# A change to a kernel

A Trainium2 kernel in raw Bass. Each change is traced through the code before it is run; then its result is given, and at the end why.

## The inputs

From the reference program:

~~~python
kernel_name = 'mk_metaformer_d1_conv_nchw256_r2_1e14a9'
~~~

The reference program's inputs, by name, type and shape:

~~~text
x: float32 [32, 128, 56, 56]
L0_conv_w: float32 [128, 128, 3, 3]
L0_conv_b: float32 [128]
L0_conv_gamma: float32 [128]
L0_conv_beta: float32 [128]
L0_ffn_attention_mask: float32 [8, 1, 1, 2048]
L0_ffn_wr: float32 [128, 1]
L0_ffn_br: float32 [1]
L0_ffn_w1: float32 [128, 512]
L0_ffn_b1: float32 [512]
L0_ffn_w2: float32 [512, 128]
L0_ffn_b2: float32 [128]
~~~

## The kernel

This version passes the check below. Parts that the changes do not touch are left out, as marked.

~~~python
import numpy as np
import concourse.bass as bass
from concourse import mybir
from contextlib import ExitStack
C = 128
SIDE = 56
TOK = SIDE * SIDE
ROWS = 8
T = ROWS * SIDE
NCH = TOK // T
TAPS = 9
PAD = SIDE + 2
TILE = 112
NT = TOK // TILE
TPG = T // TILE
HID = 512
# ... lines 17 to 22 stand in the diff
SUB = C // CAND
SLEN = TOK // SUB
ROUNDS = 8
MR_ROWS, MR_COLS = 98, 32
EPS = 1e-5
# ... lines 28 to 35 stand in the diff
    t[:, K_ID:K_ID + C] = p == q
    t[:, K_CEN:K_CEN + C] = (p == q) - 1.0 / C
    t[:, K_CAND:K_CAND + CAND - 1] = p % CAND == q[:, 1:CAND]
    t[:, K_STRI:K_STRI + C] = p < q
# ... lines 40 to 46 stand in the diff
TRANSPOSE_AT = [1, 3, 4, 5, 9, 10, 11]
VAR_AT = 11
STAT_AT = 23
NORM_AT = [31, 39, 51, 54, 63, 72, 74]
# ... lines 51 to 54 left out
SCAN_AT = 68
OUT_AT = [25, 28, 31, 34, 38, 44, 49]
GATE_OUT_AT = 17
ROWS_AT = 24
# ... lines 59 to 65 stand in the diff
    x_v = x_in.rearrange("b c h w -> (b c) (h w)")
# ... lines 67 to 72 stand in the diff
            return ctx.enter_context(nc.sbuf_tensor(name, shape, dt))
        def sem(name):
# ... lines 75 to 83 stand in the diff
        w2_c = sb("w2_c", [C, NB, C], f32)
        b1c = sb("b1c", [C, NB], f32)
        cols = sb("cols", [C, 8], f32)
        cb_c, gamma_c, beta_c, b2_c, wr_c, br_c = (cols[:, i:i + 1] for i in range(6))
        wsel_h = sb("wsel_h", [C, 2 * COLS], f16)
        wsel_l = sb("wsel_l", [C, 2 * COLS], f16)
        wr_s = sb("wr_s", [C, 1], f32)
        norms = sb("norms", [C, 2], f32)
        roots = sb("roots", [C, 2], f32)
        up = sb("up", [C, 2], f32)
        undo = sb("undo", [C, 2], f32)
        sm = sb("sm", [C, 32], f32)
        (bound, abs_sum, bn_ve, bn_r, mean_y, bias_d) = (sm[:, i:i + 1] for i in range(6))
        half = sm[:, 6:8]
# ... lines 98 to 103 stand in the diff
        neg_b = sb("neg_b", [C, 1], f32)
        cand0 = sb("cand0", [C, 1], f32)
        alpha = sb("alpha", [C, 1], f32)
# ... lines 107 to 129 stand in the diff
        rm = sb("rm", [TILE, 2, NT], f32)
# ... lines 131 to 141 stand in the diff
        cnt_c = sb("cnt_c", [C, 1], f16)
        cand_sel = sb("cand_sel", [C, CAND - 1], f16)
# ... lines 144 to 156 stand in the diff
        squares_ready = sem("squares_ready")
        squares_summed = sem("squares_summed")
        bound_ready = sem("bound_ready")
        bound_rooted = sem("bound_rooted")
        cw_centred = sem("cw_centred")
        abs_summed = sem("abs_summed")
        cw_signed = sem("cw_signed")
        cw_transposed = sem("cw_transposed")
        tables_ready = sem("tables_ready")
        var_bn_ready = sem("var_bn_ready")
# ... lines 167 to 181 stand in the diff
        x1_ready = sem("x1_ready")
        transposed = sem("transposed")
        stats_taken = sem("stats_taken")
        stat_step = sem("stat_step")
# ... lines 186 to 213 left out
        gate_in = [sem(f"gate_in{part}") for part in range(2)]
# ... lines 215 to 221 left out
        def wait_count(eng, semaphore, value):
            if not (isinstance(value, int) and value <= 0):
                eng.wait_ge(semaphore, value)
        def pairs(eng, body, first, last, lo, hi):
            for n in range(lo, first):
                body(n, n % 2)
            turns = (last - first) // 2
            with eng.Fori(0, turns) as k:
                body(k * 2 + first, first % 2)
# ... lines 231 to 236 stand in the diff
            return not is_int(n) or low <= n < high
        def cut(t, c, size=T):
            return t[:, c * size:(c + 1) * size]
        LOW_PART_AT = [p + 1 for p in NORM_AT]
        def due(table, shift, n, b, pos):
            steps = [table] if is_int(table) else table
# ... lines 243 to 247 left out
        def done(table, shift, n, pos):
            steps = [table] if is_int(table) else table
            if is_int(n):
                return sum((m - shift) * POS + p < n * POS + pos for m in range(n_img) for p in steps)
# ... lines 252 to 266 stand in the diff
                sp.dma_start(cols[:, i:i + 1], p.rearrange("(c a) -> c a", a=1)).then_inc(params_in, 16)
            sp.dma_start(wr_c, wr_in).then_inc(params_in, 16)
            sp.dma_start(br_c, br_in.rearrange("(a n) -> a n", a=1).to_broadcast([C, 1])).then_inc(params_in, 16)
# ... lines 270 to 294 stand in the diff
                sp.dma_start(out_v[bass.ds(n * C, C), PART[part]], yo[b][:, PART[part]]).then_inc(out_saved[b], 16)
            def phase2(n, b):
                if has(n + 2, 2):
                    sp.wait_ge(base_ready, n * NCH + HALF)
                    load_x(n + 2, b, 0)
                    load_y(n + 2, b, 0)
                if has(n - 1):
                    sp.wait_ge(gate_ready, n)
                    sp.dma_start(g_dram[bass.ds(n - 1, 1), :].rearrange("a (r t) -> (a r) t", t=MR_COLS),
                                 mk[:, 5, :]).then_inc(gate_saved, 16)
                if has(n + 1):
                    sp.wait_ge(rms_ready, n + 2)
# ... lines 307 to 309 left out
                if has(n):
                    sp.wait_ge(w_taken, n + 1)
                    for part in range(2):
                        count = min(NQ, NCH - part * NQ)
                        sp.dma_start(w_dram[bass.ds(n, 1), part * NQ * T:(part * NQ + count) * T]
                                     .rearrange("a (c t) -> (a c) t", t=T),
                                     wrow[part:part + (count - 1) * COLS + 1:COLS, :]).then_inc(w_saved, 16)
                    sp.wait_ge(w_saved, (n + 1) * 32)
# ... lines 318 to 320 left out
                    sp.dma_start(wk[:, :], w_n.rearrange("a (r t) -> (a r) t", t=MR_COLS)).then_inc(w_mask_in, 16)
                if has(n + 2, 2):
                    sp.wait_ge(base_ready, (n + 1) * NCH)
                    load_x(n + 2, b, 1)
                    load_y(n + 2, b, 1)
                if has(n - 1):
                    store(n - 1, 1 - b, 0)
                    store(n - 1, 1 - b, 1)
            pairs(sp, phase2, *P2, -2, n_img + 1)
            for b in range(2):
                sp.wait_ge(out_saved[b], 32 * (n_img // 2))
# ... lines 332 to 342 stand in the diff
                pool.wait_ge(relu_ready, n * NCH + c + 1)
                nc.gpsimd.tensor_tensor(cut(xb[b], c), cut(xb[b], c), zr[(b + c) % 2][:, :],
                                        ALU.add).then_inc(x1_ready, 1)
            def low_part(n, b, c):
                pool.wait_ge(th_ready, n * NCH + c + 1)
                nc.gpsimd.tensor_tensor(cut(tl, c), tr[(b + c) % 2][:, :], cut(th, c),
                                        ALU.subtract).then_inc(tl_ready, 1)
            def add_base(m, b, c):
# ... lines 351 to 353 left out
                nc.gpsimd.tensor_tensor(cut(yo[b], c), cut(yo[b], c), cut(base[b], c),
                                        ALU.add).then_inc(out_ready, 1)
            def phase2(n, b):
# ... lines 357 to 363 stand in the diff
                    for m, mb, c in due(LOW_PART_AT, 1, n, b, pos):
                        if has(m - 1):
                            pool.wait_ge(h_done, ((m - 1) * NCH + c + 1) * NB)
                            pool.wait_ge(w_done, m)
                        low_part(m, mb, c)
                    for m, mb, c in due([p + 1 for p in OUT_AT], -1, n, b, pos):
                        add_base(m, mb, c)
            pairs(pool, phase2, *P2, -2, n_img + 1)
# ... lines 372 to 410 stand in the diff
                    slot, j = divmod(pos, 2 * NB)
                    if j < NB and has(n):
                        g = n * NCH + slot
# ... lines 414 to 416 left out
                        nc.scalar.activation(hs[(b + slot) % 2][:, j, :], ps[:, H_BANK + j, 0:T],
                                             ACT.Gelu_apprx_tanh, bias=b1c[:, j:j + 1],
                                             scale=undo[:, 1:2]).then_inc(h_ready, 1)
# ... lines 420 to 432 left out
                    for m, mb, _ in due(GATE_OUT_AT, -1, n, b, pos):
# ... lines 434 to 436 left out
                        for part in range(2):
                            act.dma_start(gate_all[:, PART[part]], g_dram[bass.ds(m, 1), PART[part]]
                                          .to_broadcast([C, (HALF, NCH - HALF)[part] * T])).then_inc(gate_in[part], 16)
                    for m, mb, c in due(RELU_AT, 2, n, b, pos):
                        if c in (0, HALF):
                            act.wait_ge(xy_in[mb][c // HALF], (m - mb) * 16 + 32)
                        wait_count(act, x1_ready, m * NCH + c - 1)
                        nc.scalar.activation(zr[(mb + c) % 2][:, :], cut(y16[mb], c), ACT.Relu,
                                             bias=bn_t[:, :], scale=bn_s[:, :]).then_inc(relu_ready, 1)
                    for m, mb, c in due(LOW_PART_AT, 1, n, b, pos):
# ... lines 447 to 450 left out
                        nc.scalar.activation(cut(th, c), tr[(mb + c) % 2][:, :], ACT.Copy).then_inc(th_ready, 1)
            pairs(act, phase2, *P2, -2, n_img + 1)
        @block.vector
        def _(dve):
            done = [0]
            def link(ins):
                done[0] += 1
                ins.then_inc(prep, 1)
                dve.wait_ge(prep, done[0])
# ... lines 460 to 479 stand in the diff
            cw3 = cw.rearrange("o (i t) -> o i t", t=TAPS)
            cwc3 = cwc.rearrange("o (i t) -> o i t", t=TAPS)
            for t in range(TAPS):
# ... lines 483 to 505 stand in the diff
            V.memset(half, 0.5)
# ... lines 507 to 517 stand in the diff
            link(V.tensor_scalar(undo[:, :], undo[:, :], 1.0 / W_TOP, None, ALU.mult))
            link(V.reciprocal(up[:, :], undo[:, :]))
            V.tensor_scalar(undo[:, :], undo[:, :], 1.0 / T_SCALE, None, ALU.mult)
            V.tensor_scalar(w1_s[:, :], w1_f, up[:, 1:2], None, ALU.mult)
            link(V.tensor_scalar(wr_s[:, :], wr_c, up[:, 0:1], None, ALU.mult))
# ... lines 523 to 527 left out
            link(V.scalar_tensor_tensor(lo_c, br_c, -1.0, br_c, ALU.mult, ALU.max))
            link(V.tensor_tensor(bound, roots[:, 0:1], lo_c, ALU.add))
            link(V.tensor_scalar(bound.bitcast(i32), bound.bitcast(i32), 0x7F800000, None, ALU.bitwise_and))
            link(V.tensor_scalar(neg_b[:, :], bound, -2.0, None, ALU.mult))
            for r in range(ROUNDS):
                last = V.tensor_scalar(steps[:, r:r + 1], neg_b[:, :], -2.0 / CAND ** (r + 1), None, ALU.mult)
# ... lines 534 to 543 stand in the diff
            link(V.tensor_scalar(bn_ve, bn_mv[:, 1:2], alpha[:, :], alpha[:, :], ALU.mult, ALU.mult))
            V.tensor_scalar(bn_ve, bn_ve, EPS, None, ALU.add).then_inc(var_bn_ready, 1)
            link(V.tensor_tensor(bias_d, cb_c, mean_y, ALU.subtract))
            dve.wait_ge(bn_rooted, 1)
            link(V.tensor_tensor(bn_r, bn_r, gamma_c, ALU.mult))
            V.tensor_tensor(bn_s[:, :], bn_r, alpha[:, :], ALU.mult).then_inc(coef_ready, 1)
            V.scalar_tensor_tensor(bn_t[:, :], bias_d, bn_r, beta_c, ALU.mult, ALU.add).then_inc(coef_ready, 1)
            def tile_stats(m, c):
                dve.wait_ge(transposed, m * NCH + c + 1)
                for i in range(TPG):
                    last = V.bn_stats(st[:, c * TPG + i, :], ps[0:TILE, BC0 + c % 2, i * C:(i + 1) * C])
                last.then_inc(stats_taken, 1)
# ... lines 556 to 560 left out
            def token_variance(m):
# ... lines 562 to 567 left out
                V.tensor_scalar(ve_c, var_c, 1.0 / C / T_SCALE ** 2, EPS / T_SCALE ** 2, ALU.mult,
                                ALU.add).then_inc(var_ready, 1)
            def mean_over_std(m):
                dve.wait_ge(rstd_ready, m + 1)
                V.scalar_tensor_tensor(rm[:, 1, :], mean2, 0.5, rm[:, 0, :], ALU.mult, ALU.mult).then_inc(mr_ready, 1)
            def split_stats(m):
# ... lines 574 to 578 left out
                V.tensor_tensor(rms[:, 2, :, :], rrest[:, :, :], rms[:, 1, :, :], ALU.subtract).then_inc(rms_ready, 1)
            def scale_tokens(m, b, c):
# ... lines 581 to 583 left out
                V.tensor_tensor(ur[ring][:, :], cut(xb[b], c), ps[:, BC0, 0:T], ALU.mult).then_inc(u_ready, 1)
            def centre_tokens(m, b, c):
# ... lines 586 to 591 left out
                V.tensor_tensor(tr[ring][:, :], ur[ring][:, :], ps[:, BC1, 0:T], ALU.subtract).then_inc(t_ready, 1)
            def token_base(m, b, c):
# ... lines 594 to 598 left out
                V.scalar_tensor_tensor(cut(base[b], c), tr[ring][:, :], 1.0 / T_SCALE, cut(xb[b], c), ALU.mult,
                                       ALU.add).then_inc(base_ready, 1)
            def take_router(n):
# ... lines 602 to 604 left out
                V.tensor_scalar(wrow[:, :], ps[:, T_BANK, 0:T], undo[:, 0:1], br_c,
                                ALU.mult, ALU.add).then_inc(w_taken, 1)
            SEARCH_STEPS = 3 * ROUNDS - 1
            def count_above(n, r):
# ... lines 609 to 612 left out
                with nc.allow_low_precision(reason="integers up to SLEN"):
                    V.tensor_scalar(junk[:, :], wse[:, :], cand0[:, :] if r == 0 else cand_c, None, ALU.is_ge,
                                    ALU.add, accum_out=cnt_c[:, :]).then_inc(part_counts, 1)
            def choose(n, r):
                dve.wait_ge(counts_summed, n * ROUNDS + r + 1)
                V.tensor_scalar(reached[:, :], cnt_ps, float(TOP), None, ALU.is_ge, ALU.add,
                                accum_out=idx_c).then_inc(search_step, 1)
            def raise_end(n, r):
                dve.wait_ge(search_step, n * SEARCH_STEPS + 3 * r + 1)
                V.tensor_scalar(lo_c, idx_c, steps[:, r:r + 1], neg_b[:, :] if r == 0 else lo_c,
                                ALU.mult, ALU.add).then_inc(search_step, 1)
            def next_candidate(n, r):
                dve.wait_ge(search_step, n * SEARCH_STEPS + 3 * r + 2)
                if r + 1 < ROUNDS:
                    V.tensor_scalar(cand_c, lo_c, candc[:, r + 1:r + 2], None, ALU.add).then_inc(search_step, 1)
# ... lines 628 to 632 left out
            def find_ties(n):
# ... lines 634 to 639 left out
                V.tensor_reduce(rowe_c[R, :], ties, AX.X, ALU.add).then_inc(ties_ready, 1)
# ... lines 641 to 644 left out
            def gates(n):
# ... lines 646 to 653 left out
                V.tensor_tensor(gate, chosen, wk[:, :], ALU.mult).then_inc(gate_ready, 1)
            def apply_gate(m, b, c):
                g = m * NCH + c
                dve.wait_ge(gate_in[c // HALF], (m + 1) * 16)
                dve.wait_ge(y_taken, g + 1)
                V.tensor_tensor(cut(yo[b], c), cut(yo[b], c), cut(gate_all, c), ALU.mult).then_inc(gated, 1)
# ... lines 660 to 697 left out
                            find_ties(m)
            for n in range(-1, n_img + 1):
                phase2(n, n % 2)
# ... lines 701 to 742 stand in the diff
                wait_count(pe, t_ready if c % 2 else u_ready, done(NORM_AT, 1, n, pos))
                if c > 1:
                    pe.wait_ge(stats_taken, m * NCH + c - 1)
                for i in range(TPG):
                    lo = c * T + i * TILE
                    last = nc.tensor.transpose(ps[0:TILE, BC0 + c % 2, i * C:(i + 1) * C], xb[b][:, lo:lo + TILE], ident)
                last.then_inc(transposed, 1)
            def router(n, b, part):
# ... lines 751 to 754 left out
                for i, (w, t) in enumerate(((wsel_h, th), (wsel_h, tl), (wsel_l, th))):
                    for q, c in enumerate(chunks):
                        last = M(ps[q * COLS:(q + 1) * COLS, T_BANK, 0:T], w[:, COLS - part:2 * COLS - part], cut(t, c),
                                 start=part == 0 and i == 0, stop=c + NQ >= NCH and i == 2)
                if part == 1:
                    last.then_inc(w_done, 1)
            def rows_of_stats(m, n, pos):
                pe.wait_ge(mr_ready, m + 1)
                wait_count(pe, u_ready, done(NORM_AT, 1, n, pos))
                for q in range(2):
                    last = nc.tensor.transpose(ps[0:NT, BC0, q * C:q * C + TILE], rm[:, q, :],
                                               ident[0:TILE, 0:TILE])
                last.then_inc(stat_rows, 1)
            def spread_stats(m, b, c, n, pos):
# ... lines 769 to 772 left out
                wait_count(pe, stats_taken, done(TRANSPOSE_AT, 1, n, pos + 1))
                wait_count(pe, rms_ready, done(STAT_AT, 1, n, pos + 1))
                M(ps[:, BC0, 0:T], ones_b[0:PIECES, :], cut(rows[0:PIECES, :], c), start=True, stop=True).then_inc(bc_stats, 1)
                wait_count(pe, t_ready, g)
                M(ps[:, BC1, 0:T], ones_b[32:32 + PIECES, :], cut(rows[32:32 + PIECES, :], c), start=True, stop=True).then_inc(bc_stats, 1)
            def hidden(n, b, c, j):
# ... lines 779 to 782 left out
                bank = ps[:, H_BANK + j, 0:T]
# ... lines 784 to 786 left out
                M(bank, w1_l[:, blk], cut(th, c), start=False, stop=True).then_inc(h_done, 1)
            def output(n, b, c, j):
# ... lines 789 to 791 left out
                first, final = j == 0, j == NB - 1
                bank = ps[:, Y_BANK, 0:T]
                pe.wait_ge(h_ready, g * NB + j + 1)
                last = M(bank, w2_c[:, j, :], hs[(b + c) % 2][:, j, :], start=first, stop=final)
                if j == NB - 1:
                    last.then_inc(y_done, 1)
# ... lines 798 to 803 left out
            def transpose_ties(n):
# ... lines 805 to 808 left out
                M(off_ps, kt[R, K_STRI:K_STRI + MR_ROWS], rowe_c[R, :], start=False, stop=True).then_inc(ties_t, 1)
# ... lines 810 to 856 left out
~~~

## The check

Each version is built for the chip and then run in the instruction-level simulator with its race detector on. The run must end, and the outputs must be finite and agree with the reference within bounds. A version can fail by a data race, a semaphore race, a deadlock, NaN or inf, wrong values, a read of memory that it has not written, or a refusal by the build. The simulator fills memory that was never written with NaN and refuses most reads of bytes that still belong to an earlier tile.

## Change 1, to the kernel above

~~~diff
--- before.py
+++ after.py
@@ -17,6 +17,10 @@
 NB = HID // C
 TOP = max(1, int(0.5 * TOK)) - 1
 HALF = (NCH + 1) // 2
+PACK = 3072.0
+MEAN_FROM = 2
+MEAN_SLOT = 2
+V_RING = 3
 CAND = 16
 COLS = 32
 NQ = C // COLS
@@ -28,8 +32,8 @@
 PIECES = 3
 T_SCALE = 1024.0
 W_TOP = 2.0 ** 14
-K_ID, K_CEN, K_STRI, K_TRIU, K_ONES, K_CAND, K_CIDX, K_MHALF, K_END = (
-    0, 128, 256, 384, 416, 544, 560, 561, 561 + NT)
+K_ID, K_CEN, K_STRI, K_TRIU, K_ONES, K_CAND, K_CIDX, K_MHALF, K_MSEL, K_END = (
+    0, 128, 256, 384, 416, 544, 560, 561, 561 + NT, 561 + NT + 2 * COLS)
 def constants():
     t = np.zeros((C, K_END), np.float32)
     p, q = np.arange(C)[:, None], np.arange(C)[None, :]
@@ -40,7 +44,8 @@
     t[:, K_TRIU:K_TRIU + MR_COLS] = p <= q[:, :MR_COLS]
     t[:, K_ONES:K_ONES + C] = 1.0
     t[:, K_CIDX] = np.arange(C) % CAND
-    t[:, K_MHALF:K_END] = -0.5
+    t[:, K_MHALF:K_MSEL] = -0.5
+    t[:, K_MSEL + COLS] = 1.0 / C
     return t
 POS = 2 * NB * NCH
 RELU_AT = [9, 10, 21, 29, 34, 42, 50]
@@ -59,7 +64,8 @@
 def block_kernel(nc, consts, x_in, cw_in, cb_in, gamma_in, beta_in, wr_in, br_in, w1_in, b1_in,
                  w2_in, b2_in, out, n_img):
     f32, f32r = mybir.dt.float32, mybir.dt.float32r
-    bf16, f16, i32 = mybir.dt.bfloat16, mybir.dt.float16, mybir.dt.int32
+    bf16, f16, i32, i16 = mybir.dt.bfloat16, mybir.dt.float16, mybir.dt.int32, mybir.dt.int16
+    NP = n_img // 2
     ALU = mybir.AluOpType
     ACT = mybir.ActivationFunctionType
     AX = mybir.AxisListType
@@ -67,6 +73,7 @@
     out_v = out.rearrange("b c h w -> (b c) (h w)")
     y_dram = nc.dram_tensor("y_int", [n_img * C, TOK], f16).ap()
     g_dram = nc.dram_tensor("gate_row", [n_img, TOK], f32).ap()
+    m_dram = nc.dram_tensor("mean_row", [n_img, TOK], f32).ap()
     w_dram = nc.dram_tensor("w_row", [n_img, TOK], f32).ap()
     with ExitStack() as ctx:
         def sb(name, shape, dt):
@@ -75,9 +82,8 @@
             return ctx.enter_context(nc.semaphore(name))
         kt = sb("kt", [C, K_END], f32)
         ident = kt[:, K_ID:K_ID + C]
-        centre_r = sb("centre_r", [C, C], f32r)
         ones_b = sb("ones_b", [C, C], bf16)
-        cwT = sb("cwT", [C, TAPS, C], bf16)
+        cwT = sb("cwT", [C, TAPS, C], f32r)
         w1_h = sb("w1_h", [C, HID], f16)
         w1_l = sb("w1_l", [C, HID], f16)
         w1_s = sb("w1_s", [C, HID], f32)
@@ -98,6 +104,8 @@
         squares = sm[:, 8:10]
         wmean = sm[:, 16:16 + TAPS]
         bn_mv = sm[:, 26:28]
+        bn_early, bn_late, bn_apart = sm[:, 10:12], sm[:, 12:14], sm[:, 14:15]
+        EARLY = n_img - 2
         ident_b = sb("ident_b", [C, C], bf16)
         steps = sb("steps", [C, ROUNDS], f32)
         candc = sb("candc", [C, ROUNDS], f32)
@@ -107,23 +115,23 @@
         bn_s = sb("bn_s", [C, 1], f32)
         bn_t = sb("bn_t", [C, 1], f32)
         xb = [sb(f"xb{b}", [C, TOK], f32) for b in range(2)]
-        y16 = [sb(f"y16{b}", [C, TOK], f16) for b in range(2)]
+        y16 = [sb("y16a", [C, TOK], f16), sb("y16b", [C, TOK], i16)]
         base = [sb(f"base{b}", [C, TOK], f32) for b in range(2)]
         yo = [sb(f"yo{b}", [C, TOK], f32) for b in range(2)]
         th = sb("th", [C, TOK], f16)
         tl = sb("tl", [C, TOK], f16)
-        sg = [yo[b][:, 0:PAD * PAD // 2].bitcast(bf16).rearrange("p (r w) -> p r w", w=PAD) for b in range(2)]
-        bnst = base[0][:, 0:n_img * NCH * 6].rearrange("p (g s) -> p g s", s=6)
-        xh = [sb(f"xh{b}", [C, T], f32r) for b in range(2)]
-        xl = [sb(f"xl{b}", [C, T], f32r) for b in range(2)]
+        packs = [sb(f"packs{b}", [C, PAD * PAD], f32r) for b in range(2)]
+        pk = [t[:, :].rearrange("p (r w) -> p r w", w=PAD) for t in packs]
+        sgn = [[sb(f"sgn{b}{k}", [C, T], bf16) for k in range(2)] for b in range(2)]
         zr = [sb(f"zr{b}", [C, T], f32) for b in range(2)]
         ur = [sb(f"ur{b}", [C, T], f32) for b in range(2)]
         tr = [sb(f"tr{b}", [C, T], f32) for b in range(2)]
         hs = [sb(f"hs{b}", [C, NB, T], f32) for b in range(2)]
         cw, cwc = (o[:, TOK - C * TAPS:TOK] for o in yo)
-        cwa = base[1][:, 0:C * TAPS]
-        cws = base[1][:, C * TAPS:C * TAPS * 3 // 2].bitcast(bf16).rearrange("o (t i) -> o t i", i=C)
-        w1_f = base[1][:, 2 * C * TAPS:2 * C * TAPS + HID]
+        cwa = th[:, 0:2 * C * TAPS].bitcast(f32)
+        cws = tl[:, 0:C * TAPS].bitcast(bf16).rearrange("o (t i) -> o t i", i=C)
+        w1_f = tl[:, C * TAPS:C * TAPS + 2 * HID].bitcast(f32)
+        xs = [xb[0], xb[1], base[0], base[1]]
         rows = sb("rows", [C, TOK], bf16)
         st = sb("st", [TILE, NT, 6], f32)
         stw = sb("stw", [TILE, 6, NT], f32)
@@ -131,11 +139,13 @@
         rms = sb("rms", [NT, PIECES, 2, TILE], bf16)
         rrest = sb("rrest", [NT, 2, TILE], f32)
         wrow = sb("wrow", [C, T], f32)
+        mrow = ur
         wse = sb("wse", [C, SLEN], f32)
         junk = sb("junk", [C, SLEN], bf16)
         wk = sb("wk", [MR_ROWS, MR_COLS], f32)
         mk = sb("mk", [MR_ROWS, 8, MR_COLS], f32)
         gate_all = sb("gate_all", [C, TOK], f32)
+        bnst = gate_all[:, 0:n_img * NCH * 6].rearrange("p (g s) -> p g s", s=6)
         et = sb("et", [MR_COLS, MR_ROWS], f32)
         srch = sb("srch", [C, 8], f32)
         lo_c, cand_c, rowg_c, rowe_c, off_c, idx_c = (srch[:, i:i + 1] for i in range(6))
@@ -144,13 +154,12 @@
         reached = sb("reached", [C, CAND - 1], f32)
         ps = ctx.enter_context(nc.psum_tensor("ps", [C, 8, 512], f32))
         H_BANK, Y_BANK, T_BANK, BC0, BC1 = 0, 4, 5, 6, 7
-        CEN_BANK, CONV_BANK = 0, 2
+        V_BANK, CEN_BANK, MEAN_BANK = 0, 3, 6
         ties_sb = mk[:, 2, :]
         cnt_ps = ps[:, T_BANK, 0:CAND - 1]
         off_ps = ps[0:MR_ROWS, T_BANK, T:T + 1]
         cw_loaded = sem("cw_loaded")
         kt_loaded = sem("kt_loaded")
-        x0_begun = sem("x0_begun")
         params_in = sem("params_in")
         prep = sem("prep")
         prep_pool = sem("prep_pool")
@@ -167,15 +176,22 @@
         bn_rooted = sem("bn_rooted")
         cw_ready = sem("cw_ready")
         border_clear = sem("border_clear")
-        x_in_s = [sem(f"x_in{b}") for b in range(2)]
-        xh_ready = sem("xh_ready")
-        split_ready = sem("split_ready")
+        x_in_s = [[sem(f"x_in{b}_{part}") for part in range(2)] for b in range(2)]
+        packed = sem("packed")
+        scaled = sem("scaled")
+        high_taken = sem("high_taken")
+        decoded = sem("decoded")
+        mean_done = sem("mean_done")
+        mean_copied = sem("mean_copied")
+        mean_saved = sem("mean_saved")
+        mean_in = [sem(f"mean_in{b}") for b in range(4)]
+        levelled = sem("levelled")
+        levelled_last = sem("levelled_last")
         centred = sem("centred")
         signed = sem("signed")
         conv_done = sem("conv_done")
-        y_copied = sem("y_copied")
         bn_taken = sem("bn_taken")
-        y_saved = [sem(f"y_saved{b}") for b in range(2)]
+        y_saved = [sem(f"y_saved{part}") for part in range(2)]
         coef_ready = sem("coef_ready")
         xy_in = [[sem(f"xy_in{b}_{part}") for part in range(2)] for b in range(2)]
         relu_ready = sem("relu_ready")
@@ -231,6 +247,32 @@
                 body(k * 2 + (first + 1), (first + 1) % 2)
             for n in range(first + 2 * turns, hi):
                 body(n, n % 2)
+        def signs_upto(q, c, k):
+            return q * 2 * NCH + 2 * c + 2 - k
+        def by_mean(q, c):
+            return q >= MEAN_FROM and c < HALF
+        def centres_upto(q, c, k):
+            if q < MEAN_FROM:
+                return signs_upto(q, c, k)
+            return MEAN_FROM * 2 * NCH + (q - MEAN_FROM) * 2 * (NCH - HALF) + 2 * (c - HALF) + 2 - k
+        def centred_before(q, c):
+            if c > (HALF if q >= MEAN_FROM else 0):
+                return q, c - 1
+            return q - 1, NCH - 1
+        FIRST_CENTRES = ([(0, 4)], [(0, 5)], [(0, 6)], [(1, 0)], [(1, 1), (1, 2)], [(1, 3), (1, 4)], [(1, 5), (1, 6)])
+        FIRST_SIGNS = ([(0, 2), (0, 3)], [(0, 4)], [(0, 5)], [(0, 6)], [(1, 0)], [(1, 1), (1, 2)], [(1, 3), (1, 4)])
+        def centres_at(p, c):
+            if p == 0:
+                return FIRST_CENTRES[c]
+            return [(p + 1, c)] if p + 1 < NP and not by_mean(p + 1, c) else []
+        def signs_at(p, c):
+            if p == 0:
+                return FIRST_SIGNS[c]
+            if c == 0:
+                return [(1, 5), (1, 6)] if p == 1 else [(p, NCH - 1)]
+            return [(p + 1, c - 1)] if p + 1 < NP else []
+        def mean_cut(n, c):
+            return cut(yo[n % 2], c) if n % 4 > 1 else hs[n % 2][:, c, :]
         def is_int(n):
             return isinstance(n, int)
         def has(n, low=0, high=n_img):
@@ -252,15 +294,17 @@
             return (n + shift) * len(steps) + (sum(p < pos for p in steps) - sum(p - POS >= pos for p in steps))
         MASK_STEPS = 5
         PART = (slice(0, HALF * T), slice(HALF * T, TOK))
-        P1 = (1, n_img - 1)
         P2 = (3, n_img - 3)
         block = ctx.enter_context(nc.Block())
         @block.sync
         def _(sp):
             sp.dma_start(cw, cw_in.rearrange("o i h w -> o (i h w)")).then_inc(cw_loaded, 16)
-            sp.dma_start(xb[0][:, 0:HALF * T], x_v[0:C, 0:HALF * T]).then_inc(x0_begun, 16)
-            sp.dma_start(xb[0][:, HALF * T:TOK], x_v[0:C, HALF * T:TOK]).then_inc(x_in_s[0], 16)
-            sp.dma_start(xb[1][:, :], x_v[C:2 * C, :]).then_inc(x_in_s[1], 16)
+            def load_pair(q, part):
+                for n in (2 * q, 2 * q + 1):
+                    sp.dma_start(xs[n % 4][:, PART[part]], x_v[n * C:(n + 1) * C, PART[part]]
+                                 ).then_inc(x_in_s[q % 2][part], 16)
+            for part in range(2):
+                load_pair(0, part)
             sp.dma_start(w1_f, w1_in).then_inc(params_in, 16)
             sp.dma_start(w2_c[:, :, :], w2_in.rearrange("(n p) d -> p n d", p=C)).then_inc(params_in, 16)
             for i, p in enumerate((cb_in, gamma_in, beta_in, b2_in)):
@@ -270,25 +314,60 @@
             for j in range(NB):
                 sp.dma_start(b1c[:, j:j + 1], b1_in[j * C:(j + 1) * C].rearrange("(c a) -> c a", a=1)
                              ).then_inc(params_in, 16)
+            for part in range(2):
+                load_pair(1, part)
             def load_x(n, b, part):
                 sp.dma_start(xb[b][:, PART[part]], x_v[bass.ds(n * C, C), PART[part]]).then_inc(xy_in[b][part], 16)
             def load_y(n, b, part):
-                sp.dma_start(y16[b][:, PART[part]], y_dram[bass.ds(n * C, C), PART[part]]
+                sp.dma_start(y16[b][:, PART[part]].bitcast(f16), y_dram[bass.ds(n * C, C), PART[part]]
                              ).then_inc(xy_in[b][part], 16)
-            def phase1(n, b):
-                sp.wait_ge(split_ready, (n + 1) * NCH)
-                if has(n + 2):
-                    sp.dma_start(xb[b][:, :], x_v[bass.ds((n + 2) * C, C), :]).then_inc(x_in_s[b], 16)
+            def save_mean(n):
+                done = n - 2 * MEAN_FROM
+                sp.wait_ge(mean_copied, done + 1)
+                sp.dma_start(m_dram[n:n + 1, 0:HALF * T].rearrange("a (c t) -> (a c) t", t=T),
+                             mrow[n % 2][0:(HALF - 1) * COLS + 1:COLS, :]).then_inc(mean_saved, 16)
+                sp.wait_ge(mean_saved, (done + 1) * 16)
+                if n // 2 >= MEAN_FROM + 2:
+                    sp.wait_ge(levelled, (n // 2 - MEAN_FROM - 1) * 2 * (HALF - 1))
+                    sp.wait_ge(levelled_last, (n // 2 - MEAN_FROM - 1) * 2)
+                if n % 4 > 1:
+                    sp.dma_start(yo[n % 2][:, 0:HALF * T], m_dram[n:n + 1, 0:HALF * T].to_broadcast([C, HALF * T])
+                                 ).then_inc(mean_in[n % 4], 16)
                 else:
-                    for part in range(2):
-                        load_x(n + 2 - n_img, b, part)
-                sp.wait_ge(y_copied, (n + 1) * NCH)
-                sp.dma_start(y_dram[bass.ds(n * C, C), :], y16[b][:, :]).then_inc(y_saved[b], 16)
-            pairs(sp, phase1, 1, n_img - 2, 0, n_img)
-            for b in range(2):
-                sp.wait_ge(y_saved[b], 16 * (n_img // 2))
-                sp.wait_ge(bn_taken, (n_img - 1 + b) * NCH)
-                for part in range(2):
+                    sp.dma_start(hs[n % 2][:, :, :].rearrange("p c t -> p (c t)"), m_dram[n:n + 1, 0:HALF * T]
+                                 .to_broadcast([C, HALF * T])).then_inc(mean_in[n % 4], 16)
+            def store_y(p, part):
+                sp.wait_ge(decoded, p * NCH + (HALF, NCH)[part])
+                for n in (2 * p, 2 * p + 1):
+                    sp.dma_start(y_dram[n * C:(n + 1) * C, PART[part]], y16[n % 2][:, PART[part]].bitcast(f16)
+                                 ).then_inc(y_saved[part], 16)
+            def phase1(p):
+                if p + 2 <= NP:
+                    sp.wait_ge(signed, (p + 1) * 2 * NCH)
+                    if p + 2 < NP:
+                        load_pair(p + 2, 1)
+                    else:
+                        for b in range(2):
+                            for part in range(2):
+                                load_x(b, b, part)
+                if p:
+                    store_y(p - 1, 1)
+                if MEAN_FROM <= p + 2 < NP:
+                    for n in (2 * p + 4, 2 * p + 5):
+                        save_mean(n)
+                store_y(p, 0)
+                if p + 3 < NP:
+                    sp.wait_ge(signed, (p + 1) * 2 * NCH + 2 * HALF)
+                    load_pair(p + 3, 0)
+            sp.wait_ge(signed, 2 * HALF)
+            load_pair(2, 0)
+            for p in range(NP):
+                phase1(p)
+            store_y(NP - 1, 1)
+            for part in range(2):
+                sp.wait_ge(y_saved[part], 32 * NP)
+                sp.wait_ge(bn_taken, (NP - 1) * 2 * NCH + 2 * (HALF, NCH)[part])
+                for b in range(2):
                     load_y(b, b, part)
             def store(n, b, part):
                 sp.wait_ge(out_ready, n * NCH + (HALF, NCH)[part])
@@ -332,11 +411,36 @@
         @block.gpsimd
         def _(pool):
             for b in range(2):
-                nc.gpsimd.memset(sg[b], 0.0).then_inc(border_clear, 1)
+                nc.gpsimd.memset(packs[b][:, :].bitcast(f32), 0.0).then_inc(border_clear, 1)
             nc.gpsimd.memset(wsel_h[:, :], 0.0).then_inc(prep_pool, 1)
             nc.gpsimd.memset(wsel_l[:, :], 0.0).then_inc(prep_pool, 1)
-            pool.wait_ge(bound_ready, 1)
-            nc.gpsimd.tensor_tensor(roots[:, :], norms[:, :], half, ALU.pow).then_inc(bound_rooted, 1)
+            def level(n, c):
+                q = n // 2
+                if c == 0:
+                    pool.wait_ge(mean_in[n % 4], 16 * ((q - MEAN_FROM) // 2 + 1))
+                x_c = cut(xs[n % 4], c)
+                nc.gpsimd.tensor_tensor(x_c, x_c, mean_cut(n, c), ALU.subtract).then_inc(levelled, 1)
+            def pack(q, c):
+                if c == 0:
+                    pool.wait_ge(border_clear, 2)
+                    if q > 1:
+                        pool.wait_ge(conv_done, (q - 1) * NCH)
+                pool.wait_ge(signed, signs_upto(q, c, 0))
+                pool.wait_ge(scaled, q * NCH + c + 1)
+                first, second = (sgn[k][(q * NCH + c) % 2][:, :].rearrange("p (r w) -> p r w", w=SIDE) for k in range(2))
+                nc.gpsimd.tensor_tensor(pk[q % 2][:, 1 + c * ROWS:1 + (c + 1) * ROWS, 1:1 + SIDE], second, first,
+                                        ALU.add).then_inc(packed, 1)
+            for q in range(NP):
+                for c in range(NCH):
+                    if q >= MEAN_FROM and c < HALF - 1:
+                        for k in (1, 0):
+                            level(2 * q + k, c)
+                    if c:
+                        pack(q, c - 1)
+                pack(q, NCH - 1)
+                if q == 2:
+                    pool.wait_ge(bound_ready, 1)
+                    nc.gpsimd.tensor_tensor(roots[:, :], norms[:, :], half, ALU.pow).then_inc(bound_rooted, 1)
             pool.wait_ge(var_bn_ready, 1)
             nc.gpsimd.tensor_tensor(bn_r, bn_ve, kt[:, K_MHALF:K_MHALF + 1], ALU.pow).then_inc(bn_rooted, 1)
             def residual(n, b, c):
@@ -357,7 +461,7 @@
                 for pos in range(POS):
                     for m, mb, _ in due(VAR_AT + 1, 1, n, b, pos):
                         pool.wait_ge(var_ready, m + 1)
-                        nc.gpsimd.tensor_tensor(rm[:, 0, :], stw[:, 5, :], kt[0:TILE, K_MHALF:K_END],
+                        nc.gpsimd.tensor_tensor(rm[:, 0, :], stw[:, 5, :], kt[0:TILE, K_MHALF:K_MSEL],
                                                 ALU.pow).then_inc(rstd_ready, 1)
                     for m, mb, c in due(RELU_AT, 2, n, b, pos):
                         residual(m, mb, c)
@@ -372,39 +476,48 @@
         @block.scalar
         def _(act):
             act.dma_start(kt[:, :], consts).then_inc(kt_loaded, 16)
+            def sign(q, c):
+                for k in (1, 0):
+                    n = 2 * q + k
+                    if by_mean(q, c):
+                        if c < HALF - 1:
+                            act.wait_ge(levelled, (q - MEAN_FROM) * 2 * (HALF - 1) + 2 * c + 2 - k)
+                        else:
+                            act.wait_ge(levelled_last, (q - MEAN_FROM) * 2 + 2 - k)
+                        z = cut(xs[n % 4], c)
+                    else:
+                        act.wait_ge(centred, centres_upto(q, c, k))
+                        z = ps[:, CEN_BANK + k, 0:T]
+                    chunk = q * NCH + c
+                    wait_count(act, packed, chunk - 1)
+                    nc.scalar.activation(sgn[k][chunk % 2][:, :], z, ACT.Sign).then_inc(signed, 1)
+                act.wait_ge(signed, signs_upto(q, c, 1))
+                nc.scalar.activation(sgn[1][chunk % 2][:, :], sgn[1][chunk % 2][:, :], ACT.Copy,
+                                     scale=PACK).then_inc(scaled, 1)
+            for c in range(2):
+                sign(0, c)
             act.wait_ge(cw_centred, 1)
-            nc.scalar.activation(cwa, cwc, ACT.Abs, accum_out=abs_sum).then_inc(abs_summed, 1)
             nc.scalar.activation(cws, cwc.rearrange("o (i t) -> o t i", t=TAPS),
                                  ACT.Sign).then_inc(cw_signed, 1)
             for t in range(TAPS):
                 act.wait_ge(cw_transposed, t + 1)
-                nc.scalar.activation(cwT[:, t, :], ps[:, t % 2, 0:C // 2].bitcast(bf16),
+                nc.scalar.activation(cwT[:, t, :], ps[:, V_BANK + t % 2, 0:C // 2].bitcast(bf16),
                                      ACT.Copy).then_inc(cw_ready, 1)
-            def sign(n, b, c):
-                g = n * NCH + c
-                act.wait_ge(centred, g + 1)
-                if c == 0:
-                    if has(n - 2):
-                        act.wait_ge(conv_done, (n - 1) * NCH)
-                    if is_int(n) and n < 2:
-                        act.wait_ge(border_clear, n + 1)
-                bank = CEN_BANK + (b + c) % 2
-                nc.scalar.activation(sg[b][:, 1 + c * ROWS:1 + (c + 1) * ROWS, 1:1 + SIDE],
-                                     ps[:, bank, 0:T].rearrange("p (r w) -> p r w", w=SIDE),
-                                     ACT.Sign).then_inc(signed, 1)
-            for c in range(NCH):
-                sign(0, 0, c)
-            def phase1(n, b):
+            def take_high(p, c):
+                chunk = p * NCH + c
+                act.wait_ge(conv_done, chunk + 1)
+                if p:
+                    act.wait_ge(y_saved[c // HALF], p * 32)
+                    act.wait_ge(bn_taken, (p - 1) * 2 * NCH + 2 * c + 2)
+                nc.scalar.activation(cut(y16[1], c), ps[:, V_BANK + chunk % V_RING, 0:T], ACT.Copy,
+                                     scale=1.0 / PACK).then_inc(high_taken, 1)
+            for p in range(NP):
                 for c in range(NCH):
-                    act.wait_ge(conv_done, n * NCH + c + 1)
-                    if c == 0 and has(n - 2):
-                        act.wait_ge(y_saved[b], (n - b) * 8)
-                        act.wait_ge(bn_taken, (n - 1) * NCH)
-                    nc.scalar.activation(cut(y16[b], c), ps[:, CONV_BANK + (b + c) % 2, 0:T],
-                                         ACT.Copy).then_inc(y_copied, 1)
-                    if has(n + 1):
-                        sign(n + 1, 1 - b, c)
-            pairs(act, phase1, 3, n_img - 1, 0, n_img)
+                    for q, d in signs_at(p, c):
+                        sign(q, d)
+                    take_high(p, c)
+                if p == 0:
+                    nc.scalar.activation(cwa, cwc, ACT.Abs, accum_out=abs_sum).then_inc(abs_summed, 1)
             act.wait_ge(coef_ready, 2)
             def phase2(n, b):
                 for pos in range(POS):
@@ -460,20 +573,6 @@
             V = nc.vector
             dve.wait_ge(kt_loaded, 16)
             V.tensor_copy(ident_b[:, :], ident).then_inc(tables_ready, 1)
-            V.tensor_copy(centre_r[:, :], kt[:, K_CEN:K_CEN + C]).then_inc(tables_ready, 1)
-            def split(n, b, c):
-                g = n * NCH + c
-                if is_int(n) and n == 0:
-                    if c in (0, HALF):
-                        dve.wait_ge(x_in_s[0] if c else x0_begun, 16)
-                elif c == 0:
-                    dve.wait_ge(x_in_s[b], (n - b) * 8 + 16)
-                wait_count(dve, centred, g - 1)
-                V.tensor_copy(xh[(b + c) % 2][:, :], cut(xb[b], c)).then_inc(xh_ready, 1)
-            def split_low(n, b, c):
-                dve.wait_ge(xh_ready, n * NCH + c + 1)
-                V.tensor_tensor(xl[(b + c) % 2][:, :], cut(xb[b], c), xh[(b + c) % 2][:, :].bitcast(f32),
-                                ALU.subtract).then_inc(split_ready, 1)
             dve.wait_ge(cw_loaded, 16)
             link(V.tensor_reduce(wmean, cw.rearrange("o (i t) -> o t i", t=TAPS), AX.X, ALU.add))
             link(V.tensor_scalar(wmean, wmean, 1.0 / C, None, ALU.mult))
@@ -483,23 +582,44 @@
                 last = V.tensor_scalar(cwc3[:, :, t], cw3[:, :, t], wmean[:, t:t + 1], -1.0, ALU.subtract, ALU.max)
             link(last)
             V.tensor_scalar(cwc, cwc, 1.0, None, ALU.min).then_inc(cw_centred, 1)
-            for c in range(NCH):
-                split(0, 0, c)
-                split_low(0, 0, c)
-            def batch_stats(n, b, c):
-                g = n * NCH + c
-                dve.wait_ge(y_copied, g + 1)
-                V.bn_stats(bnst[:, bass.ds(g, 1), :], cut(y16[b], c)).then_inc(bn_taken, 1)
-            def phase1(n, b):
+            def batch_stats(p, c):
+                for k in range(2):
+                    g = (2 * p + k) * NCH + c
+                    dve.wait_ge(high_taken if k else decoded, p * NCH + c + 1)
+                    V.bn_stats(bnst[:, g:g + 1, :], cut(y16[k], c)).then_inc(bn_taken, 1)
+            def copy_mean(n):
+                done = n - 2 * MEAN_FROM
+                dve.wait_ge(mean_done, done + 1)
+                if done > 1:
+                    dve.wait_ge(mean_saved, (done - 1) * 16)
+                V.tensor_copy(mrow[n % 2][:, :], ps[:, MEAN_BANK + n % 2, 0:T]).then_inc(mean_copied, 1)
+            def level_last(n):
+                q = n // 2
+                dve.wait_ge(mean_in[n % 4], 16 * ((q - MEAN_FROM) // 2 + 1))
+                x_c = cut(xs[n % 4], HALF - 1)
+                V.tensor_tensor(x_c, x_c, mean_cut(n, HALF - 1), ALU.subtract).then_inc(levelled_last, 1)
+            def decode(p, c):
+                chunk = p * NCH + c
+                dve.wait_ge(high_taken, chunk + 1)
+                if p:
+                    dve.wait_ge(y_saved[c // HALF], p * 32)
+                    dve.wait_ge(bn_taken, (p - 1) * 2 * NCH + 2 * c + 1)
+                V.scalar_tensor_tensor(cut(y16[0], c), cut(y16[1], c), -PACK, ps[:, V_BANK + chunk % V_RING, 0:T],
+                                       ALU.mult, ALU.add).then_inc(decoded, 1)
+            def phase1(p):
                 for c in range(NCH):
-                    if has(n + 1):
-                        split(n + 1, 1 - b, c)
-                        split_low(n + 1, 1 - b, c)
+                    if c == MEAN_SLOT + 1 and MEAN_FROM <= p + 2 < NP:
+                        for k in range(2):
+                            copy_mean(2 * p + 4 + k)
+                    if c == HALF - 1 and MEAN_FROM <= p + 1 < NP:
+                        for k in (1, 0):
+                            level_last(2 * p + 2 + k)
                     if c:
-                        batch_stats(n, b, c - 1)
-                    elif has(n - 1):
-                        batch_stats(n - 1, 1 - b, NCH - 1)
-            phase1(0, 0)
+                        batch_stats(p, c - 1)
+                    elif 0 < p < NP - 1:
+                        batch_stats(p - 1, NCH - 1)
+                    decode(p, c)
+            phase1(0)
             dve.wait_ge(params_in, 16 * N_PARAMS)
             V.tensor_copy(cand_sel[:, :], kt[:, K_CAND:K_CAND + CAND - 1])
             V.tensor_copy(ones_b[:, :], kt[:, K_ONES:K_ONES + C])
@@ -507,11 +627,11 @@
             V.tensor_tensor(squares[:, 0:1], wr_c, wr_c, ALU.mult)
             link(V.tensor_tensor(w1_s[:, :], w1_f, w1_f, ALU.mult))
             V.tensor_reduce(squares[:, 1:2], w1_s[:, :], AX.X, ALU.add).then_inc(squares_ready, 1)
-            phase1(1, 1)
+            phase1(1)
             dve.wait_ge(squares_summed, 1)
-            link(V.tensor_scalar(norms[:, :], ps[:, BC0, 0:2], float(C), 1e-30, ALU.mult, ALU.add))
+            link(V.tensor_scalar(norms[:, :], ps[:, T_BANK, 0:2], float(C), 1e-30, ALU.mult, ALU.add))
             V.tensor_scalar(norms[:, 1:2], norms[:, 1:2], 1.0 / C, None, ALU.mult).then_inc(bound_ready, 1)
-            phase1(2, 0)
+            phase1(2)
             dve.wait_ge(bound_rooted, 1)
             link(V.tensor_scalar(undo[:, :].bitcast(i32), roots[:, :].bitcast(i32), 0x7F800000, None,
                                  ALU.bitwise_and))
@@ -534,10 +654,22 @@
             link(last)
             link(V.tensor_scalar(candc[:, :], steps[:, :], kt[:, K_CIDX:K_CIDX + 1], None, ALU.mult))
             link(V.tensor_tensor(cand0[:, :], neg_b[:, :], candc[:, 0:1], ALU.add))
-            pairs(dve, phase1, 3, n_img - 1, 3, n_img)
-            batch_stats(n_img - 1, (n_img - 1) % 2, NCH - 1)
+            for p in range(3, NP - 1):
+                phase1(p)
+            batch_stats(NP - 2, NCH - 1)
+            dve.wait_ge(bn_taken, EARLY * NCH)
+            V.bn_aggr(bn_early, bnst[:, 0:EARLY * NCH, :])
+            phase1(NP - 1)
+            batch_stats(NP - 1, NCH - 1)
             dve.wait_ge(bn_taken, n_img * NCH)
-            link(V.bn_aggr(bn_mv, bnst[:, :, :]))
+            link(V.bn_aggr(bn_late, bnst[:, EARLY * NCH:n_img * NCH, :]))
+            share = EARLY / n_img
+            link(V.tensor_tensor(bn_apart, bn_early[:, 0:1], bn_late[:, 0:1], ALU.subtract))
+            V.scalar_tensor_tensor(bn_mv[:, 0:1], bn_apart, share, bn_late[:, 0:1], ALU.mult, ALU.add)
+            link(V.scalar_tensor_tensor(bn_apart, bn_apart, share, bn_apart, ALU.mult, ALU.mult))
+            V.tensor_scalar(bn_early[:, 1:2], bn_early[:, 1:2], share, None, ALU.mult)
+            link(V.tensor_tensor(bn_late[:, 1:2], bn_late[:, 1:2], bn_apart, ALU.add))
+            link(V.scalar_tensor_tensor(bn_mv[:, 1:2], bn_late[:, 1:2], 1.0 - share, bn_early[:, 1:2], ALU.mult, ALU.add))
             dve.wait_ge(abs_summed, 1)
             link(V.tensor_scalar(alpha[:, :], abs_sum, 1.0 / (C * TAPS), None, ALU.mult))
             link(V.scalar_tensor_tensor(mean_y, bn_mv[:, 0:1], alpha[:, :], cb_c, ALU.mult, ALU.add))
@@ -701,42 +833,59 @@
         @block.tensor
         def _(pe):
             M = nc.tensor.matmul
-            pe.wait_ge(tables_ready, 2)
+            def centre(q, c):
+                for k in (1, 0):
+                    if k and (c == 0 or c == HALF):
+                        pe.wait_ge(x_in_s[q % 2][c // HALF], 32 * (q // 2 + 1))
+                    before = centred_before(q, c)
+                    if before[0] >= 0:
+                        pe.wait_ge(signed, signs_upto(*before, k))
+                    M(ps[:, CEN_BANK + k, 0:T], kt[:, K_CEN:K_CEN + C], cut(xs[(2 * q + k) % 4], c),
+                      start=True, stop=True).then_inc(centred, 1)
+            def token_means(q):
+                pe.wait_ge(x_in_s[q % 2][0], 32 * (q // 2 + 1))
+                for k in range(2):
+                    done = 2 * q + k - 2 * MEAN_FROM
+                    if done > 1:
+                        pe.wait_ge(mean_copied, done - 1)
+                    for c in range(HALF):
+                        last = M(ps[c * COLS:(c + 1) * COLS, MEAN_BANK + k, 0:T],
+                                 kt[:, K_MSEL + COLS:K_MSEL + 2 * COLS], cut(xs[(2 * q + k) % 4], c),
+                                 start=True, stop=True)
+                    last.then_inc(mean_done, 1)
+            def conv(p, c):
+                chunk = p * NCH + c
+                pe.wait_ge(packed, p * NCH + min(c + 2, NCH))
+                wait_count(pe, decoded, chunk - V_RING + 1)
+                bank = ps[:, V_BANK + chunk % V_RING, 0:T].rearrange("p (r w) -> p r w", w=SIDE)
+                for t in range(TAPS):
+                    dy, dx = divmod(t, 3)
+                    last = M(bank, cwT[:, t, :], pk[p % 2][:, c * ROWS + dy:c * ROWS + dy + ROWS, dx:dx + SIDE],
+                             start=t == 0, stop=t == TAPS - 1)
+                last.then_inc(conv_done, 1)
+            pe.wait_ge(kt_loaded, 16)
+            for c in range(2):
+                centre(0, c)
+            pe.wait_ge(tables_ready, 1)
             pe.wait_ge(cw_signed, 1)
             for t in range(TAPS):
                 wait_count(pe, cw_ready, t - 1)
-                nc.tensor.transpose(ps[:, t % 2, 0:C // 2].bitcast(bf16), cws[:, t, :],
+                nc.tensor.transpose(ps[:, V_BANK + t % 2, 0:C // 2].bitcast(bf16), cws[:, t, :],
                                     ident_b[:, :]).then_inc(cw_transposed, 1)
             pe.wait_ge(cw_ready, TAPS)
-            def centre(n, b, c):
-                g = n * NCH + c
-                pe.wait_ge(split_ready, g + 1)
-                wait_count(pe, signed, g - 1)
-                bank = ps[:, CEN_BANK + (b + c) % 2, 0:T]
-                M(bank, centre_r[:, :], xh[(b + c) % 2][:, :], start=True, stop=False)
-                M(bank, centre_r[:, :], xl[(b + c) % 2][:, :], start=False, stop=True).then_inc(centred, 1)
-            def conv(n, b, c):
-                g = n * NCH + c
-                pe.wait_ge(signed, n * NCH + min(c + 2, NCH))
-                wait_count(pe, y_copied, g - 1)
-                bank = ps[:, CONV_BANK + (b + c) % 2, 0:T].rearrange("p (r w) -> p r w", w=SIDE)
-                for t in range(TAPS):
-                    dy, dx = divmod(t, 3)
-                    last = M(bank, cwT[:, t, :], sg[b][:, c * ROWS + dy:c * ROWS + dy + ROWS, dx:dx + SIDE],
-                             start=t == 0, stop=t == TAPS - 1)
-                last.then_inc(conv_done, 1)
-            for c in range(NCH):
-                centre(0, 0, c)
-            def phase1(n, b):
+            for c in range(2, 4):
+                centre(0, c)
+            for p in range(NP):
                 for c in range(NCH):
-                    conv(n, b, c)
-                    if has(n + 1):
-                        centre(n + 1, 1 - b, c)
-            phase1(0, 0)
-            pe.wait_ge(squares_ready, 1)
-            M(ps[:, BC0, 0:2], kt[:, K_ONES:K_ONES + C], squares, start=True, stop=True).then_inc(squares_summed, 1)
-            pairs(pe, phase1, *P1, 1, n_img)
-            pe.wait_ge(y_copied, n_img * NCH)
+                    conv(p, c)
+                    for q, d in centres_at(p, c):
+                        centre(q, d)
+                    if c == (MEAN_SLOT if p else NCH - 1) and MEAN_FROM <= p + 2 < NP:
+                        token_means(p + 2)
+                if p == 0:
+                    pe.wait_ge(squares_ready, 1)
+                    M(ps[:, T_BANK, 0:2], kt[:, K_ONES:K_ONES + C], squares, start=True, stop=True).then_inc(squares_summed, 1)
+            pe.wait_ge(decoded, NP * NCH)
             pe.wait_ge(bn_taken, n_img * NCH)
             def transposes(m, b, c, n, pos):
                 pe.wait_ge(x1_ready, m * NCH + c + 1)
~~~

### Trace

**Step 1. Inventory, in diff order.**
- Constants: PACK 3072, MEAN_FROM 2, MEAN_SLOT 2, V_RING 3. `kt` gains K_MSEL (64 columns, one of them 1/C).
- `NP = n_img // 2`; new DRAM `m_dram`.
- Buffers: `centre_r`, `sg`, `xh`, `xl` go. `packs` (f32r) and `sgn` (bf16) come, `cwT` becomes f32r and `y16[1]` i16. `cwa`, `cws`, `w1_f` move into `th`/`tl`. `xs` covers `xb` and `base`, `bnst` moves to `gate_all`, `mrow = ur`.
- PSUM: V_BANK 0 to 2, CEN_BANK 3 and 4, MEAN_BANK 6 and 7; squares move to T_BANK 5.
- Semaphores: `packed`, `scaled`, `high_taken`, `decoded`, `mean_*`, `levelled*`, split `x_in_s`, and `y_saved` now by part; `x0_begun`, `xh_ready`, `split_ready`, `y_copied` go.
- Schedule helpers `centres_at`, `signs_at`, `mean_cut`.
- SP: pair loads, mean save and broadcast, `store_y`. Pool: `level`, `pack`. ACT: `sign`, `take_high`. DVE: `batch_stats`, `copy_mean`, `level_last`, `decode`, two-part aggregation. PE: `centre`, `token_means`, `conv`.

**Step 2. Sizes.** C=128, TOK=3136, T=448, NCH=7, HALF=4, NB=4. `packs` add 2·3364·4 = 26912 bytes, `sgn` 3584, `cwT` 2304 and `kt` 256; 7168 leave with `xh`/`xl` and 512 with `centre_r`. Growth is 25376 bytes. The printed allocations total near 199000 bytes, against about 208 KiB usable. About 14 KB remains, so space is not the issue on the printed lines.

**Step 3. Do the aliases collide?** `cw`/`cwc` take `yo` columns 1984 to 3135, and the mean broadcast fills `yo[..., 0:1792]`: disjoint. `cws` takes `tl` 0 to 1151 and `w1_f` 1152 to 2175: disjoint. The `hs` broadcast is 4·448 = 1792 elements, equal to HALF·T. K_MSEL = 589 and K_END = 653; the selector slice is columns 621 to 652, its first being 1/C.

**Step 4. Packing arithmetic.** `first` sums to at most 9·128 = 1152, below 1536. The total is at most 1152·3073, about 3.54 million, below 2^24. `take_high` multiplies by 1/3072 and stores i16. The fraction is at most 0.375, so a rounding conversion recovers the odd image; the Trainium skill does not say how ScalarE rounds to i16. `decode` subtracts it through `-PACK`. The 12 significant bits of 3071 or 3073 must survive f32r, a width also not stated. Both stay open as value questions.

**Step 5. Sign order on ACT.** Before the loop come (0,0), (0,1). For p=0 come (0,2),(0,3); (0,4); (0,5); (0,6); (1,0); (1,1),(1,2); (1,3),(1,4). For p=1, c=0 come (1,5),(1,6), then (2,0) to (2,5); p=2 begins with (2,6). This is linear, as `signs_upto` assumes.

**Step 6. May x be reloaded too early?** `load_pair(2, 0)` waits `signed` ≥ 8, which covers the signs of (0,0) to (0,3), both images. Each sign follows its centre matmul by `centred`. `load_pair(p + 2, 1)` waits (p+1)·14, all of pair p. Both cover their readers.

**Step 7. The conv ring, first trips.** `wait_count(pe, decoded, chunk - V_RING + 1)`: chunks 0, 1, 2 need nothing, chunk 3 needs 1, chunk 4 needs 2, chunk 5 needs 3, chunk 6 needs 4. Bank chunk%3 was last read by decode(chunk-3), so the bound is exact. The ring needs DVE to decode chunk 3 before conv(0,6).

**Step 8. Does DVE reach decode(0,3) freely?** `phase1(0)` on DVE:
- c=0: decode(0,0), `decoded` = 1.
- c=1: `batch_stats(0,0)`, decode(0,1), `decoded` = 2.
- c=2: `batch_stats(0,1)`, decode(0,2), `decoded` = 3.
- c=3: `if c == MEAN_SLOT + 1 and MEAN_FROM <= p + 2 < NP`. MEAN_SLOT+1 = 3 and p+2 = 2. NP exceeds 2, since DVE calls `phase1(2)` outright and P2 is (3, n_img - 3). So `copy_mean(4)` is issued ahead of decode(0,3).

`copy_mean(4)`: `done` = 4 - 4 = 0, then `dve.wait_ge(mean_done, 1)`. Everything behind it on the DVE stream stands.

**Step 9. Who raises `mean_done` to 1?** Only `last.then_inc(mean_done, 1)` in `token_means`. PE calls it under `if c == (MEAN_SLOT if p else NCH - 1)`. For p=0 the expression gives NCH-1 = 6, not 2, so the call follows conv(0,6) in PE order. The preloop calls only `centre` and the transposes.

conv(0,6) first performs `wait_ge(decoded, 4)`. The fourth `decoded` increment is decode(0,3) on DVE, sitting behind the wait for `mean_done`.

**Step 10. Is there any way out of the ring?** Could the wait be skipped? `wait_count` omits it only for an int ≤ 0; here the value is 4. Could `decoded` rise elsewhere? Its only `then_inc` is in `decode`. Could the matmuls of token_means overtake? The wait is in PE's own stream, and the reorder in the skill's TensorE page is only LDWEIGHTS pulled ahead, with matmuls in program order. Could Pool or ACT supply it? Neither increments either semaphore. The cycle is closed:
DVE `mean_done` ≥ 1 → PE token_means(2) → conv(0,6) → `decoded` ≥ 4 → DVE decode(0,3) → behind DVE's wait.

**Step 11. Is the start reachable up to there?** conv(0,5) needs `packed` ≥ 7, hence the signs of (0,6), issued by ACT after take_high(0,2), whose input conv(0,2) is free. PE centres (0,4), (0,5), (0,6) after conv(0,0) to conv(0,2). Pool packs need `scaled` and `signed`, both supplied. PE thus gets to conv(0,6) and stops; ACT stops at take_high(0,6), and SP stops in `save_mean(4)` on `mean_copied`.

**Step 12. Would a later trip hang too?** For p=1, PE calls token_means(3) after conv(1,2), chunk 9, which needs `decoded` 7. DVE has decoded chunk 9 before its c=3, so this order is consistent. Only the first trip is crossed.

**Step 13. Remaining places.** Final PE waits on `decoded` NP·7 and `bn_taken` n_img·7 cover banks 0 to 5. Mean banks 6 and 7 are ordered through copy, save, `mean_in`, level and sign. The split aggregation uses share s: s(1-s)·d² enters via (s·d)·d, later scaled by 1-s, which is right.

**Step 14. Weighing.** The rounding and f32r questions concern values and would show only if the run finished. The cycle in steps 8 to 10 depends on no timing and sits in the first pair. The forecast is a hang: DVE waits in `copy_mean(4)` for a mean that PE computes only after a convolution waiting on DVE.

Verdict before the run: it deadlocks (chance of passing: 3 in 100).

### Result

The version deadlocked.

~~~text
DeadlockException: Deadlock detected!
simulate(): machine quiescent with 57 timeline(s) still parked — deadlock:
  core 0 I-13153: parked on SemWait { wait: SyncWait { sync_type: semaphore, id: 125, ant_name: Some("decoded"), wait_mode: sem_ge_imm, wait_value: Some(4), wait_reg: None }, receive_overhead_ns: 29 }
  core 0 I-1950: parked on SemWait { wait: SyncWait { sync_type: semaphore, id: 137, ant_name: Some("conv_done"), wait_mode: sem_ge_imm, wait_value: Some(7), wait_reg: None }, rece
~~~

## Why change 1 failed

Another version passed the same check. Against the failing version:

~~~diff
--- before.py
+++ after.py
@@ -71,7 +71,7 @@
     AX = mybir.AxisListType
     x_v = x_in.rearrange("b c h w -> (b c) (h w)")
     out_v = out.rearrange("b c h w -> (b c) (h w)")
-    y_dram = nc.dram_tensor("y_int", [n_img * C, TOK], f16).ap()
+    y_dram = [nc.dram_tensor(f"y_int{b}", [NP * C, TOK], (f16, i16)[b]).ap() for b in range(2)]
     g_dram = nc.dram_tensor("gate_row", [n_img, TOK], f32).ap()
     m_dram = nc.dram_tensor("mean_row", [n_img, TOK], f32).ap()
     w_dram = nc.dram_tensor("w_row", [n_img, TOK], f32).ap()
@@ -319,7 +319,7 @@
             def load_x(n, b, part):
                 sp.dma_start(xb[b][:, PART[part]], x_v[bass.ds(n * C, C), PART[part]]).then_inc(xy_in[b][part], 16)
             def load_y(n, b, part):
-                sp.dma_start(y16[b][:, PART[part]].bitcast(f16), y_dram[bass.ds(n * C, C), PART[part]]
+                sp.dma_start(y16[b][:, PART[part]], y_dram[b][bass.ds((n - b) * (C // 2), C), PART[part]]
                              ).then_inc(xy_in[b][part], 16)
             def save_mean(n):
                 done = n - 2 * MEAN_FROM
@@ -338,8 +338,8 @@
                                  .to_broadcast([C, HALF * T])).then_inc(mean_in[n % 4], 16)
             def store_y(p, part):
                 sp.wait_ge(decoded, p * NCH + (HALF, NCH)[part])
-                for n in (2 * p, 2 * p + 1):
-                    sp.dma_start(y_dram[n * C:(n + 1) * C, PART[part]], y16[n % 2][:, PART[part]].bitcast(f16)
+                for b in range(2):
+                    sp.dma_start(y_dram[b][p * C:(p + 1) * C, PART[part]], y16[b][:, PART[part]]
                                  ).then_inc(y_saved[part], 16)
             def phase1(p):
                 if p + 2 <= NP:
@@ -608,7 +608,7 @@
                                        ALU.mult, ALU.add).then_inc(decoded, 1)
             def phase1(p):
                 for c in range(NCH):
-                    if c == MEAN_SLOT + 1 and MEAN_FROM <= p + 2 < NP:
+                    if p and c == MEAN_SLOT + 1 and MEAN_FROM <= p + 2 < NP:
                         for k in range(2):
                             copy_mean(2 * p + 4 + k)
                     if c == HALF - 1 and MEAN_FROM <= p + 1 < NP:
@@ -619,6 +619,9 @@
                     elif 0 < p < NP - 1:
                         batch_stats(p - 1, NCH - 1)
                     decode(p, c)
+                if p == 0:
+                    for k in range(2):
+                        copy_mean(4 + k)
             phase1(0)
             dve.wait_ge(params_in, 16 * N_PARAMS)
             V.tensor_copy(cand_sel[:, :], kt[:, K_CAND:K_CAND + CAND - 1])
~~~

The message shows one instruction parked on `decoded` at 4 and another on `conv_done` at 7. These fit PE's conv(0,6), through `wait_count(pe, decoded, chunk - V_RING + 1)` = 6 - 3 + 1, and ACT's take_high(0,6), through `act.wait_ge(conv_done, chunk + 1)`. The engine names are inferred from the code.

On DVE, `if c == MEAN_SLOT + 1 and MEAN_FROM <= p + 2 < NP:` is true at p=0, c=3. `copy_mean(4)` therefore waits for `mean_done` 1 when only three decodes have been issued. PE issues `token_means(2)` under `if c == (MEAN_SLOT if p else NCH - 1)`, which for p=0 is after conv(0,6). That conv needs the fourth decode, which stands behind DVE's wait. The cycle is DVE `mean_done` → PE conv(0,6) → `decoded` 4 → DVE.

The deciding rule comes from the code: each engine's stream passes its waits in order, and `mean_done` and `decoded` each have a single producer. The repair adds `if p and` to the DVE condition and calls `copy_mean(4 + k)` after all seven decodes when p is 0. It also splits `y_dram` into an f16 and an i16 tensor, which changes no semaphore wait or increment and has no part in the cycle. The DVE place then matches PE's special case, so the cycle is cured. A chip would hang too: the waits are real instructions, and the debugging page names an unsatisfiable set of waits as a cause of hangs. That was not run on a chip.

The trace in hindsight. The forecast was right. Step 8 found `copy_mean(4)` ahead of decode(0,3), and step 9 placed its producer behind conv(0,6); step 10 closed the cycle. The stopping places in step 11, conv(0,6) and take_high(0,6), agree with both printed waits: `decoded` 4 and `conv_done` 7. SP parked on `mean_copied` follows from the code but is not in the printed part of the message. Step 4 left the i16 rounding and the f32r width open. The passing version keeps that arithmetic and its values agreed in the simulator; the chip's rounding remains not run. The space figure in step 2 recounts to about 198800 bytes and the build went through.

To carry over. When a pipeline gives its first trip a special slot on one engine (`MEAN_SLOT if p else NCH - 1`), check that the consumer's wait on the other engine has the same exception. Count whether work queued behind that wait, here the decode that frees a three-bank ring, is needed for the producer to get there.
